# A change to a kernel

A Trainium2 kernel in raw Bass. Each change is traced through the code before it is run; then its result is given, and at the end why.

## The inputs

From the reference program:

~~~python
kernel_name = 'mk_gnn_ffn_d2_gnn_r8_707b2c'
~~~

The reference program's inputs, by name, type and shape:

~~~text
x: float32 [6250, 256]
src: int32 [206250]
dst: int32 [206250]
edge_weight: float32 [206250]
L0_gnn_W: float32 [256, 256]
L0_gnn_att_src: float32 [4, 64]
L0_gnn_att_dst: float32 [4, 64]
L0_gnn_bias: float32 [256]
L0_ffn_Wr: float32 [256, 8]
L0_ffn_br: float32 [8]
L0_ffn_ln_g: float32 [8, 256]
L0_ffn_ln_b: float32 [8, 256]
L0_ffn_W1: float32 [8, 256, 1024]
L0_ffn_b1: float32 [8, 1024]
L0_ffn_W2: float32 [8, 1024, 256]
L0_ffn_b2: float32 [8, 256]
L1_gnn_W1: float32 [256, 256]
L1_gnn_b1: float32 [256]
L1_gnn_W2: float32 [256, 256]
L1_gnn_b2: float32 [256]
L1_ffn_W_gat: float32 [256, 16]
L1_ffn_att_src: float32 [4, 4]
L1_ffn_att_dst: float32 [4, 4]
L1_ffn_b_gat: float32 [16]
L1_ffn_ln_gamma: float32 [16]
L1_ffn_ln_beta: float32 [16]
L1_ffn_W1: float32 [4, 256, 512]
L1_ffn_b1: float32 [4, 512]
L1_ffn_W2: float32 [4, 512, 256]
L1_ffn_b2: float32 [4, 256]
L1_ffn_edge_index: int32 [2, 131072]
~~~

## The kernel

This version passes the check below. Parts that the changes do not touch are left out, as marked.

~~~python
from contextlib import ExitStack
import concourse.bass as bass
from concourse import mybir
F32 = mybir.dt.float32
I32 = mybir.dt.int32
U32 = mybir.dt.uint32
ALU = mybir.AluOpType
ACT = mybir.ActivationFunctionType
AX = mybir.AxisListType
P = 128
N = 6250
D = 256
# ... lines 13 to 22 left out
GRP = 8
RINGS = 4
# ... lines 25 to 477 left out
class TileTables:
    PLACE, LANDED, ROOM = 32, 64, 96
    def __init__(self, sh, layer, tag, planned_block, first_dst, rounds0):
        self.sh, self.tag, self.src, self.rounds0 = sh, tag, (planned_block, first_dst), rounds0
# ... lines 482 to 503 left out
    def on_vector(self, v):
# ... lines 505 to 516 left out
        for j in range(RINGS):
            then(v.tensor_scalar(TI, TF, float(RINGS - j), None, ALU.add))
            then(v.tensor_scalar(TI, TI, 2, None, ALU.logical_shift_right))
            then(v.tensor_scalar(self.TAB[at, j:SG * RINGS:RINGS], TI, float(16 * GRP), float(self.rounds0 * 16 * GRP),
# ... lines 521 to 530 left out
def graph_pass(sh, tag, planned, planned_block, table, width, acc, acc_zeroed, gather_done, rounds0, keep=None, gmax=None,
# ... lines 532 to 536 left out
    HG = GRP // 2
# ... lines 538 to 546 left out
    with Scope(nc) as sc:
# ... lines 548 to 564 left out
            pM = [sc.ps(f"{tag}_pM{j}", [P, 512]) for j in range(BANKS)]
        else:
            pM = [sc.ps(f"{tag}_pM{j}", [P, HG, width]) for j in range(BANKS)]
        if attend:
            ST = sc.sb(f"{tag}_ST", [P, GRP, P])
            PAIRS = GRP // 2
            Z = sc.sb(f"{tag}_Z", [P, 2, 2, GRP, HEADS])
            L = sc.sb(f"{tag}_L", [P, 2, 2, GRP, HEADS])
            ARG = sc.sb(f"{tag}_ARG", [P, 2, GRP, HEADS])
            pT = sc.ps(f"{tag}_pT", [P, GRP, P])
            pAX = sc.ps(f"{tag}_pA", [P, 512])
            pA = pAX[:, 0:2 * GRP * HEADS].rearrange("p (a u h) -> p a u h", a=2, u=GRP)
            pF = sc.ps(f"{tag}_pF", [P, 512])
            pN = pF[:, 256:256 + P]
            p1 = pF[:, 384:385]
            before, totals = pAX[:, 128:128 + NB + 1], pAX[:, 256:256 + NB + 1]
        block = sc.block()
        n_loads = (5 if ranking else 3) * 16
        def over_groups(eng, step):
            for r in range(RINGS):
                step(0, r)
            with eng.Fori(1, RND - 1) as it:
                for r in range(RINGS):
                    step(it, r)
            for r in range(RINGS):
                step(RND - 1, r)
        def over_groups_sorting(eng, step, between=None, after=None):
            half = 1 + sort.SWEEP
            for r in range(RINGS):
                step(0, r, "prepare")
            with eng.Fori(1, half) as it:
                for r in range(RINGS):
                    step(it, r, "count", (it - 1) * 2 + r // 2)
            if between is not None:
                between()
            with eng.Fori(half, half + sort.SWEEP) as it:
                for r in range(RINGS):
                    step(it, r, "rank", (it - half) * 2 + r // 2)
            if after is not None:
                after()
            for rnd in range(half + sort.SWEEP, RND):
                for r in range(RINGS):
                    step(rnd, r)
        def last(rnd, r):
            return isinstance(rnd, int) and rnd * RINGS + r == SG - 1
        def first(rnd, r):
            return isinstance(rnd, int) and rnd * RINGS + r == 0
        def gathered(eng, rnd, r):
            eng.wait_ge(gather_done[r], (rnd + rounds0 + 1) * 16 * GRP)
        def turned(k):
            return 1 if isinstance(k, int) and k == 0 else k * PAIRS - 1
        def spread_out(k):
            return k * PAIRS + 2
        def summed(k, pair):
            return k * PAIRS + 5 + pair
        def factors(par):
            n = GRP * HEADS
            return pF[:, par * n:(par + 1) * n].rearrange("p (u h) -> p u h", h=HEADS)
        @block.sync
        def _(sp):
            sp.dma_start(IDX[:, :], planned[0] if attend else src_tiles).then_inc(s["loaded"], 16)
            sp.dma_start(REL[:, :], planned[1]).then_inc(s["loaded"], 16)
            if attend:
                sp.dma_start(BLK[:, :], planned_block).then_inc(s["loaded"], 16)
            if ranking:
                sp.dma_start(DST, sort.dst_t).then_inc(s["loaded"], 16)
                sp.dma_start(SRC, sort.src_t).then_inc(s["loaded"], 16)
            if not attend:
                sp.dma_start(WT[:, :], planned[2]).then_inc(s["loaded"], 16)
                with sp.Fori(0, TG - AHEAD) as g:
                    sums = sp.value_load(tables.summed(g), min_val=1, max_val=2 * SG)
                    sp.wait_ge(s["sum"], sums)
                    sp.sem_inc(s["room"], 1)
        @block.gpsimd
        def _(pool):
            pool.wait_ge(s["loaded"], n_loads)
            def step_attending(k):
                r = k % RINGS
                if k >= RINGS:
                    pool.wait_ge(s["part"], summed(k - RINGS, PAIRS - 1))
# ... lines 645 to 651 stand in the diff
                at_least(pool, s["room"], g - AHEAD + 1)
# ... lines 653 to 659 stand in the diff
            if attend:
                pool.iota(RANK, [[P, NTF]], base=P * NTS, channel_multiplier=1,
                          allow_small_or_imprecise_dtypes=True).then_inc(s["rank0"], 1)
                for k in range(SG):
                    step_attending(k)
                pool.wait_ge(s["prep"], 7)
                pool.wait_ge(s["addr"], 4)
                sort.place(pool, tail)
            else:
                for g in range(TG):
                    step_placing(g)
                sort.place(pool, tail)
        @block.vector
        def _(v):
            v.wait_ge(s["loaded"], n_loads)
            v.wait_ge(*acc_zeroed)
            def prepare(r):
                if r == 0:
                    v.tensor_scalar(sort.PAIR[:, :, 0], SRC, N - 1, None, ALU.min).then_inc(s["prep"], 1)
                    v.tensor_scalar(TI, DST, P - 1, None, ALU.bitwise_and).then_inc(s["prep"], 1)
                    v.tensor_copy(KEY[:, :], sh.iota[:, 0:NB + 1]).then_inc(s["prep"], 1)
                elif r == 1:
                    v.wait_ge(s["prep"], 3)
                    v.tensor_copy(sort.PAIR[:, :, 1].bitcast(F32), TI).then_inc(s["prep"], 1)
                    v.memset(KEY[:, NB:NB + 1], -1.0).then_inc(s["prep"], 1)
                elif r == 2:
                    v.wait_ge(s["prep"], 5)
                    v.tensor_scalar(TI, DST, 7, None, ALU.logical_shift_right).then_inc(s["prep"], 1)
                else:
                    v.wait_ge(s["prep"], 6)
                    v.tensor_copy(HI, TI).then_inc(s["prep"], 1)
                    v.sem_inc(s["rank"], 2)
            def bases():
                base = Chain(v, s["base"])
                v.wait_ge(s["prefix"], 1)
                base(v.tensor_scalar(TB[:, :], totals, float(P - 1), None, ALU.add))
                base(v.tensor_scalar(TB[:, :], TB[:, :], 7, None, ALU.logical_shift_right))
                base(v.tensor_copy(CNT[:, :], TB[:, :]))
                base(v.tensor_tensor_scan(BASE[:, :], sh.ones[:, 0:NB + 1], CNT[:, :], 0.0, ALU.mult, ALU.add))
                base(v.tensor_tensor(sort.FIRST[:, :], BASE[:, :], CNT[:, :], ALU.subtract))
                base(v.scalar_tensor_tensor(BASE[:, :], sort.FIRST[:, :], float(P), before, ALU.mult, ALU.add))
                base(v.tensor_scalar(BASE[:, :], BASE[:, :], -1.0, None, ALU.add))
                v.wait_ge(s["rank0"], 1)
            def scan_block(b, j):
                v.wait_ge(s["eq"], b + NB + 2)
                v.wait_ge(s["rank"], b + 2)
                v.tensor_tensor_scan(SCAN, p1.broadcast_to([P, NTF]), EQ[j], BASE[:, bass.ds(b, 1)],
                                     ALU.mult, ALU.add).then_inc(s["scan"], 1)
            def keep_ranks(b, j):
                v.wait_ge(s["scan"], b + 1)
                v.sem_inc(s["scan_seen"], 1)
                v.copy_predicated(RANK, EQ[j].bitcast(I32), SCAN).then_inc(s["rank"], 1)
            def addresses():
                addr = Chain(v, s["addr"])
                v.wait_ge(s["rank"], NB + 3)
                addr(v.tensor_copy(SCAN.bitcast(I32), RANK))
                addr(v.tensor_scalar(EQ[0].bitcast(I32), SCAN.bitcast(I32), P - 1, None, ALU.bitwise_and))
                addr(v.tensor_scalar(EQ[1].bitcast(I32), SCAN.bitcast(I32), 7, None, ALU.logical_shift_right))
                addr(v.scalar_tensor_tensor(sort.ADDR[:, :], EQ[0].bitcast(I32), float(NTT), EQ[1].bitcast(I32),
                                            ALU.mult, ALU.add))
            regs = [v.alloc_register(f"{tag}_v{u}") for u in range(GRP)]
            def onehots(rnd, r):
                k = rnd * RINGS + r
                if not isinstance(k, int) or k >= RINGS:
                    v.wait_ge(s["part"], summed(k - RINGS, PAIRS - 1))
                v.tensor_tensor(S[:, r], pN.unsqueeze(1).broadcast_to([P, GRP, P]),
                                REL[:, bass.ds(k * GRP, GRP)].unsqueeze(2).broadcast_to([P, GRP, P]),
                                ALU.is_equal).then_inc(s["onehot"], 1)
            def onehot(rnd, r, u):
                k = rnd * RINGS + r
                rel = REL[:, bass.ds(k * GRP + u, 1)]
                if u == 0:
                    at_least(v, s["sum"], (k - RINGS + 1) * 2)
                v.tensor_scalar(S[:, r, u, :], sh.iota[:, :], rel, WT[:, bass.ds(k * GRP + u, 1)],
                                ALU.is_equal, ALU.mult).then_inc(s["onehot"], 1)
            def node_sums(blk):
                return acc[:, bass.ds(blk, 1), :].rearrange("p a d -> p (a d)")
            def add(k, u, blk):
                j = k * GRP + u
                if u % 2 == 0:
                    v.wait_ge(s["part"], summed(k, u // 2))
                at_least(v, s["added"], j)
                v.tensor_tensor(node_sums(blk), pM[u % BANKS][:, 0:width], node_sums(blk), ALU.add).then_inc(s["added"], 1)
            def add_of_half(rnd, r, u, blk):
                k = rnd * RINGS + r
                if u % HG == 0:
                    v.wait_ge(s["sum"], k * 2 + u // HG + 1)
                at_least(v, s["added"], k * GRP + u)
                v.tensor_tensor(node_sums(blk), pM[r % 2 * 2 + u // HG][:, u % HG, :], node_sums(blk),
# ... lines 749 to 818 left out
        if not attend:
            @block.scalar
            def _(a):
                with a.Fori(0, SG) as k:
                    landed = [a.value_load(tables.landed(k, j), min_val=1, max_val=2 * SG * 16 * GRP) for j in range(RINGS)]
                    for done, count in zip(gather_done, landed):
                        a.wait_ge(done, count)
                    a.sem_inc(s["tiles"], 1)
        if attend:
            @block.scalar
            def _(a):
# ... lines 830 to 838 left out
                def step(rnd, r, phase=None, b=None):
# ... lines 840 to 842 left out
                    at_least(a, s["gp"], k * HG)
# ... lines 844 to 859 left out
        def _(pe):
# ... lines 861 to 903 left out
            def step_weighted(rnd, r):
# ... lines 905 to 908 left out
                for half in range(2):
                    at_least(pe, s["added"], (k - 2) * GRP + (half + 1) * HG)
                    for u in range(half * HG, (half + 1) * HG):
                        rows = G[:, :, :, :].rearrange("p r u d -> p (r u) d")[:, bass.ds(at[u], 1), :]
                        m = pe.matmul(pM[r % 2 * 2 + half][:, u % HG, :], S[:, r, u, :], rows.rearrange("p a d -> p (a d)"),
# ... lines 914 to 1264 left out
def slot_pass(sh, tag, sort, slot, offset_of, table, ad_at, gmax, pS_all, dense, slot_rows, gather_done, rounds0):
# ... lines 1266 to 1279 left out
    with Scope(nc) as sc:
# ... lines 1281 to 1349 left out
        def _(pool):
            node_of_slot = slot[:, :, :].rearrange("p t c -> p (t c)")
            for k in range(SGF):
                r = k % RINGS
                at_least(pool, s["sum"], k - RINGS + 1)
                for u in range(GRP):
                    pool.indirect_dma_start(G[:, r, u, :], None, table, bass.IndirectOffsetOnAxis(
                        ap=node_of_slot[:, 2 * (k * GRP + u):2 * (k * GRP + u) + 1].bitcast(U32), axis=0)).then_inc(gather_done[r], 16)
        @block.vector
        def _(v):
# ... lines 1360 to 1381 left out
            def step(it, g):
                k, r, par = number(it, g), g % RINGS, g % 2
                v.wait_ge(s["ad"], k + 1)
                v.wait_ge(gather_done[r], (round_of(it, g) + rounds0[r] + 1) * 16 * GRP)
# ... lines 1386 to 2073 left out
def build(nc, a, out):
    def dram(name, shape):
        return nc.dram_tensor(name, shape, F32, kind="Internal").ap()
    with ExitStack() as ctx:
# ... lines 2078 to 2088 left out
        gather_done = [sh.lasting_sem(f"gather_done{j}") for j in range(RINGS)]
# ... lines 2090 to 2097 left out
        with Scope(nc) as layer:
# ... lines 2099 to 2104 left out
            graph_pass(sh, "g0", planned, planned_block, table0, D + HEADS, acc, (acc_zeroed[0], NB), gather_done, 0,
# ... lines 2106 to 2109 left out
        with Scope(nc) as layer:
# ... lines 2111 to 2134 left out
            graph_pass(sh, "g1", planned, planned_block, table1, D, acc, (acc_zeroed[1], 1), gather_done, graph_rounds,
# ... lines 2136 to 2139 left out
        with Scope(nc) as layer:
# ... lines 2141 to 2155 left out
            slot_pass(sh, "q", sort, slot, offset_of, table2, ad_at, gmax, pS_all, dense, slot_rows, gather_done,
# ... lines 2157 to 2202 left out
~~~

## The check

Each version is built for the chip and then run in the instruction-level simulator with its race detector on. The run must end, and the outputs must be finite and agree with the reference within bounds. A version can fail by a data race, a semaphore race, a deadlock, NaN or inf, wrong values, a read of memory that it has not written, or a refusal by the build. The simulator fills memory that was never written with NaN and refuses most reads of bytes that still belong to an earlier tile.

## Change 1, to the kernel above

~~~diff
--- before.py
+++ after.py
@@ -645,7 +645,7 @@
                 for u in range(GRP):
                     pool.indirect_dma_start(G[:, r, u, :], None, table, bass.IndirectOffsetOnAxis(
                         ap=IDX[:, k * GRP + u:k * GRP + u + 1].bitcast(U32), axis=0)).then_inc(gather_done[r], 16)
-                    if u == HG - 1:
+                    if u == HG:
                         pool.wait_ge(gather_done[r], (k // RINGS + rounds0) * 16 * GRP + 16 * HG)
             def step_placing(g):
                 r = g % RINGS
@@ -653,7 +653,7 @@
                 for u in range(GRP):
                     pool.indirect_dma_start(G[:, r, u, :], None, table, bass.IndirectOffsetOnAxis(
                         ap=IDX[:, g * GRP + u:g * GRP + u + 1].bitcast(U32), axis=0)).then_inc(gather_done[r], 16)
-                    if u == HG - 1:
+                    if u == HG:
                         pool.wait_ge(gather_done[r], (g // RINGS + rounds0) * 16 * GRP + 16 * HG)
                 if g >= TG - place:
                     sort.place(pool, 1)
~~~

### Trace

1. The diff has two hunks.
   - Hunk 1, attending pass: `if u == HG - 1:` becomes `if u == HG:` in the gather loop on Pool. It touches `gather_done[r]`, the ring slots `G[:, r, u, :]` and the moment at which Pool stops.
   - Hunk 2, `step_placing(g)`: the same edit with `g` in place of `k`. The threshold of each `wait_ge` is unchanged.

2. Constants: `GRP = 8`, `HG = GRP // 2` = 4, `RINGS = 4`. One gather adds 16, a group adds 128, and the mid-group threshold is base + 64, with base = (`k // RINGS + rounds0`) * 128.

3. Old order, k = 0, r = 0, rounds0 = 0: the gathers u = 0..3 are issued, and Pool then waits for 64. Only four gathers of this group are out, worth exactly 64, so the wait is met only when all four have finished. Gathers u = 4..7 follow.

4. New order, same trip: u = 0..4 are issued, five gathers worth up to 80, and only then comes `pool.wait_ge(gather_done[r], ... + 16 * HG)` at 64. Can it hang? No: 80 is at least 64, and the increments need nothing further from Pool. That holds at each group, the last included, since u always reaches 4.

5. Is the base settled when a later group reuses the ring? For k = 5, r = 1, base = 128 and the wait is for 192. Before its gathers comes `pool.wait_ge(s["part"], summed(k - RINGS, PAIRS - 1))`, here for group 1. The matmuls behind that count use group 1's data; the consumer's helper `gathered` waits for `(rnd + rounds0 + 1) * 16 * GRP` = 128. The body that calls it is left out, but with that count the base is complete. The only open increments on ring 1 are then the five new gathers, ranging from 128 to 208, with the wait at 192. The last group, SG - 1, has the same shape.

6. Which increments meet 64 of 80? Is gather 4 forced to finish after gathers 0..3? All five are issued from Pool on one queue. The Trainium skill's DMA page says that two DMAs through the same engine are not ordered in completion, and that a DMA's 16 increments come from up to 16 engines that finish independently. Gather 4 may post increments before gather 2 has posted all of its own. Thus {0,1,2,3}, {0,1,2,4}, or a mix of partial counts can each give 64. The same page warns of exactly this arithmetic when DMAs in flight share a semaphore: the earlier one's wait can pass on the later one's increments. No instruction between the issue of gather 4 and the wait orders them. This suspicion stays open and becomes the finding.

7. Does hunk 2 differ? In `step_placing`, `at_least(pool, s["room"], g - AHEAD + 1)` gates reuse of a ring, and `sp.wait_ge(s["sum"], sums)` precedes each `room` increment. Base = (`g // RINGS + rounds0`) * 128. For g = 0, rounds0 = `graph_rounds`, five gathers can add 80 above base while the wait is for base + 64. The ambiguity is the same. The value of `AHEAD` is left out, but the five gathers of one group suffice.

8. Does any data depend on the half wait? The consumers use whole-group counts: `gathered` needs base + 128, the scalar loop uses `tables.landed`, whose entries are built from multiples of `16 * GRP`, and `slot_pass` waits for `(... + 1) * 16 * GRP`. At a whole-group count all eight gathers have landed, since their full sum is just 128. No read of `G` therefore relies on the half wait, so wrong values, unwritten reads and a data race on `G` close here.

9. Legality and space: no operand, tile or index changes. Pool already ran this same wait. Before the stop, one more gather of the group is outstanding; descriptor occupancy in the Pool carveout cannot be formed from the printed lines, but one extra gather of 128 rows is a small growth. After the wait three more are issued instead of four.

10. Weighing: the values would come out right, since the half wait guards no data. What remains is that a wait for 64 now stands behind five unordered gathers worth 80, in every group of both graph passes, so different increments can satisfy it. The very first attending group already shows it, whatever the timing. A pass would need the checker to treat gathers of one Pool queue as completing in order, which the DMA page does not grant. The forecast is a semaphore race on `gather_done[0]` at the first group's mid wait.

Verdict before the run: it fails with a semaphore race (chance of passing: 16 in 100).

### Result

The version failed with a semaphore race.

~~~text
SemaphoreRace: Pool (I-1448) waits for semaphore $100 gather_done0 >= 64, which can be met by Pool (I-1433) (incremented it to 16), Pool (I-1436) (incremented it to 32), Pool (I-1439) (incremented it to 48), Pool (I-1442) (incremented it to 64) and also by Pool (I-1436) (incremented it to 32), Pool (I-1439) (incremented it to 48), Pool (I-1442) (incremented it to 64), Pool (I-1445) (incremented it to 80): on hardware the wait may pass after either.
~~~

## Trying a fix

Steps 6 and 10 found this: on gather_done0 the wait for 64 stands behind five gathers, I-1433 to I-1445, worth 80. The repair must count all five, 16 * (HG + 1), where the moved stop stays; step 7's copy in step_placing needs the same.

~~~diff
--- before.py
+++ after.py
@@ -647,5 +647,5 @@
                         ap=IDX[:, k * GRP + u:k * GRP + u + 1].bitcast(U32), axis=0)).then_inc(gather_done[r], 16)
                     if u == HG:
-                        pool.wait_ge(gather_done[r], (k // RINGS + rounds0) * 16 * GRP + 16 * HG)
+                        pool.wait_ge(gather_done[r], (k // RINGS + rounds0) * 16 * GRP + 16 * (HG + 1))
             def step_placing(g):
                 r = g % RINGS
@@ -655,5 +655,5 @@
                         ap=IDX[:, g * GRP + u:g * GRP + u + 1].bitcast(U32), axis=0)).then_inc(gather_done[r], 16)
                     if u == HG:
-                        pool.wait_ge(gather_done[r], (g // RINGS + rounds0) * 16 * GRP + 16 * HG)
+                        pool.wait_ge(gather_done[r], (g // RINGS + rounds0) * 16 * GRP + 16 * (HG + 1))
                 if g >= TG - place:
                     sort.place(pool, 1)
~~~

Five gathers give exactly base + 80, so only all five can meet the wait, and the last three are ordered after it. Consumers still count 128 per group, and nothing new can hang, since the increments need no later Pool step. Descriptor room is the new risk: the stop comes one gather later, but three instead of four remain from the preceding group, so eight across two groups stays the total. A pass is likely. Chance of passing: 93 in 100.

The patched version passed the check.

The run confirms the cause: with the threshold at base + 80 the race is gone, though the patched version was not run on a chip. The patch cures the fault and keeps the stop after u = 4. It gives up the fifth gather's overlap with the stop, which must now wait for it. The forecast's "eight across two groups" does not count open gathers of earlier groups. The `step_placing` hunk was not tested alone, and no further place to mend is printed.

## Why change 1 failed

A wait for at least a count of DMA increments above a settled base is definite only if each increment that it does not count is ordered after the wait or after the increments that it counts. Gather 4 is ordered after neither, so with no other order among the five the threshold must be their full sum above the settled base. This rests on the DMA page of the Trainium skill: completion is not ordered, and a later DMA's increments can fill an earlier wait. Before the change, `if u == HG - 1:` left exactly four gathers of the group open, so all of them were required.

On a chip the wait could also pass early. The printed consumers wait for whole-group counts, so harm to data is unlikely (not run).

The trace in hindsight. The forecast was right. Step 6 decided it, and step 10 placed it correctly at the first group's wait on ring 0.

The message settles the doubt of step 10: the checker does not take gathers of one Pool queue as completing in order. Steps 5 and 8 rest partly on left-out lines, since the calls of `gathered` and part of the building of the `landed` table are not printed. Step 7's same fault in `step_placing` is not named by the message, which reports one wait only; the patched version mends it in both loops. The descriptor room raised in step 9 gave no failure in the patched version's run, which has the same gather and stop order; its limit on a chip stays open.

To carry over. When a wait on a DMA semaphore moves past another gather that increments it, recount the increments then open above a settled base. Any that the threshold leaves out must be ordered after the wait or after the increments that it counts; otherwise different subsets can meet it.
